# A change to a kernel

A Trainium2 kernel in raw Bass. Each change is traced through the code before it is run; then its result is given, and at the end why.

## The inputs

From the reference program:

~~~python
kernel_name = 'mk_prb_d1_jaxref_r8_ec2a3d'
~~~

The reference program's inputs, by name, type and shape:

~~~text
L0_attn_x: float32 [32, 256, 128]
L0_attn_w_down_q: float32 [64, 128]
L0_attn_w_down_kv: float32 [64, 128]
L0_attn_w_up_q: float32 [1024, 64]
L0_attn_w_up_k: float32 [1024, 64]
L0_attn_w_up_v: float32 [1024, 64]
L0_attn_w_out: float32 [128, 1024]
L0_attn_ln_scale: float32 [128]
L0_attn_ln_bias: float32 [128]
L0_ffn_W_fc: float32 [512, 128]
L0_ffn_W_proj: float32 [128, 512]
~~~

## The kernel

This version passes the check below. Parts that the changes do not touch are left out, as marked.

~~~python
from contextlib import ExitStack
import numpy as np
import concourse.bass as bass
from concourse import mybir
F32 = mybir.dt.float32
F32R = mybir.dt.float32r
ALU = mybir.AluOpType
ACT = mybir.ActivationFunctionType
AXIS_X = mybir.AxisListType.X
B, S, D = 32, 256, 128
H, DH, L = 16, 64, 64
F = 512
P = 128
TT = S // P
PAIRS = H // 2
STEPS = B * PAIRS
UNROLL = 2
BODY = UNROLL * PAIRS
FC = F // P
# ... lines 20 to 23 left out
CHUNKS = PAIRS // 2
# ... lines 25 to 27 left out
def done(n):
    return n + 1 + HEAD
def outside(n, end):
    return isinstance(n, int) and not 0 <= n < end
LAST = B - 1
def is_last(b):
    return isinstance(b, int) and b == LAST
def spike_levels():
    f = np.float32
# ... lines 37 to 44 left out
    for k in range(NUM_STEPS):
        low, high = np.array([0.0, 4.0], f).view(np.int32)
        while high - low > 1:
            mid = np.int32((int(low) + int(high)) // 2)
# ... lines 49 to 55 stand in the diff
            return ctx.enter_context(nc.sbuf_tensor(name, shape, dt))
        def pb(name, shape):
            return ctx.enter_context(nc.psum_tensor(name, shape, F32))
        def sem(name):
            return ctx.enter_context(nc.semaphore(name))
        turned = sb("turned", [P, 2, Q, GROUP, S])
# ... lines 62 to 68 stand in the diff
        wup_lo = sb("wup_lo", [P, 2, H * DH], F32R)
        wdown_sb = sb("wdown_sb", [P, 2 * L])
        wkv_sb = sb("wkv_sb", [P, L])
        wvo_sb = sb("wvo_sb", [P, PAIRS, D])
        ln_sb = sb("ln_sb", [P, 2])
        wfc_sb = sb("wfc_sb", [P, F])
        wproj_sb = sb("wproj_sb", [P, FC, D])
        rope_sb = sb("rope_sb", [P, 2, 2, S])
        cos_sb, sin_sb = rope_sb[:, 0, :, :], rope_sb[:, 1, :, :]
        ident_sb = sb("ident_sb", [P, P])
        minus_half = sb("minus_half", [P, 2, TT])
        x_sb = sb("x_sb", [P, 2, TT, D])
        xn_sb = sb("xn_sb", [P, 2, TT, D])
        z_sb = sb("z_sb", [P, TT, D])
        stats = sb("stats", [P, TT, 6])
        moments = sb("moments", [P, TT, 2])
        neg_mean = sb("neg_mean", [P, TT])
        var_eps = sb("var_eps", [P, 2, TT])
        rstd = sb("rstd", [P, 2, TT])
        shift = sb("shift", [P, 2, TT])
        h_t = sb("h_t", [P, 2, S])
        xn_t = sb("xn_t", [P, 2, S])
        latent = sb("latent", [P, 2, 2, S], F32R)
        ckv = sb("ckv", [P, 2, TT, L])
        relu_sb = sb("relu_sb", [P, FC, S])
        count = sb("count", [P, 2, S])
        acc_t = sb("acc_t", [P, S])
        early = sb("early", [P, 2, TT, D])
        resid = sb("resid", [P, 2, TT * D])
        out_sb = sb("out_sb", [P, 2, TT, D])
        raw = sb("raw", [P, 2, 2, 2, S])
        partner = sb("partner", [P, 2, 2, 2, S])
# ... lines 101 to 113 stand in the diff
        ps_a = pb("ps_a", [P, 512])
        ps_b = pb("ps_b", [P, 512])
        levels = spike_levels()
        w_input, w_up, w_rope, w_later = sem("w_input"), sem("w_up"), sem("w_rope"), sem("w_later")
        x_loaded = [sem(f"x_loaded{i}") for i in range(2)]
        stored = [sem(f"stored{i}") for i in range(2)]
        setup_dve = sem("setup_dve")
        setup_pool = sem("setup_pool")
        setup_pe = sem("setup_pe")
        setup_act = sem("setup_act")
        dve_waited, pool_waited, sp_waited, act_waited = (sem("dve_waited"), sem("pool_waited"), sem("sp_waited"),
                                                          sem("act_waited"))
        up_ready = sem("up_ready")
        cos_ready, raw_ready, sin_ready = sem("cos_ready"), sem("raw_ready"), sem("sin_ready")
# ... lines 128 to 136 stand in the diff
        moved = [sem(f"moved{i}") for i in range(2)]
        copied = [sem(f"copied{i}") for i in range(2)]
        u_ready = sem("u_ready")
        u_evac = sem("u_evac")
        stats_ready, moments_ready = sem("stats_ready"), sem("moments_ready")
        eps_ready, rstd_ready, shift_ready = sem("eps_ready"), sem("rstd_ready"), sem("shift_ready")
        xn_ready, z_ready = sem("xn_ready"), sem("z_ready")
        tr_ready, tr_evac = sem("tr_ready"), sem("tr_evac")
        cc_ready = sem("cc_ready")
        latent_hi, latent_split = sem("latent_hi"), sem("latent_split")
        ckv_mm, ckv_ready = sem("ckv_mm"), sem("ckv_ready")
        fc_ready, relu_done, sq_done = sem("fc_ready"), sem("relu_done"), sem("sq_done")
        y_ready = sem("y_ready")
        res_ready = sem("res_ready")
        lif = sem("lif")
        final_done = sem("final_done")
        last_norm, last_out = sem("last_norm"), sem("last_out")
# ... lines 154 to 166 stand in the diff
                eng.sem_inc(s, HEAD)
        input_loads = [(ident_sb[:, :], ident), (wdown_sb[:, :], wdown), (ln_sb[:, :], ln_cols)]
# ... lines 169 to 175 stand in the diff
        x_v = x.rearrange("b (t p) d -> b p t d", p=P)
        out_v = out.rearrange("b (t p) d -> b p t d", p=P)
        block = ctx.enter_context(nc.Block())
        def run(eng, prologue, step):
# ... lines 180 to 184 left out
            with eng.Fori(1, B // UNROLL - 2) as i:
                for s in range(BODY):
                    step(i, s)
            for last in (B // UNROLL - 2, B // UNROLL - 1):
# ... lines 189 to 192 left out
        def _(sp):
            def load_x(n, par):
                sp.dma_start(x_sb[:, par, :, :], x_v[n]).then_inc(x_loaded[par], 16)
            def store(b, par):
                sp.wait_ge(final_done, done(b))
                sp.dma_start(out_v[b], out_sb[:, par, :, :]).then_inc(stored[par], 16)
            def move(g, s, rows_of):
                par = (s // GROUP) % 2
                sp.wait_ge(turn_done, done(g))
                sp.sem_inc(sp_waited, 1)
                sp.wait_ge(u_ready, done(g - 2 * GROUP))
                for rows in rows_of:
                    for block_of in range(Q):
                        sp.dma_start(gathered[32 * block_of:32 * block_of + 32, par, rows, :, :, :, :, :],
                                     turned[32 * rows:32 * rows + 32, par, block_of, :, :]).then_inc(moved[par], 16)
            def exchange(g, s):
                duo = s // 2
                sp.wait_ge(rope_done, done(g - 4))
                sp.sem_inc(sp_waited, 1)
                sp.wait_ge(raw_ready, done(g))
                for odd in range(2):
                    sp.dma_start(partner[1 - odd::2, duo % 2, :, :, :], raw[odd::2, duo % 2, :, :, :])\
                        .then_inc(swapped[duo % 2], 16)
# ... lines 216 to 221 stand in the diff
                    sp.dma_start(dst, src).then_inc(w_input, 16)
                for dst, src in up_loads:
                    sp.dma_start(dst, src).then_inc(w_up, 16)
                load_x(1, 1)
                for dst, src in rope_loads:
                    sp.dma_start(dst, src).then_inc(w_rope, 16)
                for dst, src in later_loads:
                    sp.dma_start(dst, src).then_inc(w_later, 16)
            def step(i, s):
                g, b0, p = i * BODY + s, s // PAIRS, s % PAIRS
                b, turn = i * UNROLL + b0, LEAD["turn"]
                if p == 0 and not outside(b + 1, B) and not outside(b + 3, B):
                    sp.wait_ge(res_ready, done(b + 1))
                    load_x(b + 3, 1 - b0)
                if (s + turn) % GROUP == GROUP - 1 and not outside(g + turn, STEPS):
# ... lines 237 to 242 stand in the diff
                if p == 3:
                    if not outside(b - 2, B):
                        store(b - 2, b0)
                    if not outside(b, B):
                        sp.wait_ge(res_ready, done(b))
                        keep_residual(b0)
            run(sp, prologue, step)
            for b in (B - 2, B - 1):
                store(b, b % 2)
            for par in range(2):
                sp.wait_ge(stored[par], 16 * (B // 2) + 16)
        @block.tensor
        def _(pe):
            def project(g, s, i):
                if s % PAIRS == 0:
                    pe.wait_ge(latent_split, done(i * UNROLL + s // PAIRS))
                pe.wait_ge(cos_ready, done(g - 1))
                cols = slice((s % PAIRS) * P, (s % PAIRS + 1) * P)
                for which in range(2):
                    bank, rhs = ps_qk[:, which, :], latent[:, (s // PAIRS) % 2, which, :]
# ... lines 263 to 265 left out
            def scores(g, s):
                pe.wait_ge(rope_done, done(g))
                pe.wait_ge(exp_done, done(g - 2))
                for t in range(TT):
                    for h in range(2):
                        rows = slice(h * DH, (h + 1) * DH)
                        last = nc.tensor.matmul(ps_s[:, s % 2, h, t, :], qk[rows, s % 4, 0, t * P:(t + 1) * P],
                                                qk[rows, s % 4, 1, :], start=True, stop=True)
# ... lines 274 to 280 stand in the diff
                if s % PAIRS == 0:
                    pe.wait_ge(ckv_ready, done(i * UNROLL + s // PAIRS))
                for kt in range(TT):
                    for h in range(2):
                        last = nc.tensor.matmul(
                            ps_u[h * L:(h + 1) * L, 0:S], ckv[:, (s // PAIRS) % 2, kt, :],
                            gathered[:, (s // GROUP) % 2, :, s % GROUP, h, kt, :, :].rearrange("p i t r -> p t i r"),
                            start=(kt == 0), stop=(kt == TT - 1))
                last.then_inc(u_ready, 1)
            def transpose_inputs(n, par):
                pe.wait_ge(latent_split, done(n - 1))
                pe.wait_ge(xn_ready, done(n))
                pe.wait_ge(z_ready, done(n))
                pe.wait_ge(relu_done, done(2 * (n - 2) + 1))
                for src, at in ((z_sb[:, :, :], 0), (xn_sb[:, par, :, :], S)):
                    for t in range(TT):
                        last = nc.tensor.transpose(ps_a[:, at + t * P:at + (t + 1) * P], src[:, t, :], ident_sb[:, :])
                last.then_inc(tr_ready, 1)
            def latents(n, par):
                pe.wait_ge(tr_evac, done(n))
                nc.tensor.matmul(ps_a[:, 0:S], wdown_sb[:, :], h_t[:, par, :], start=True, stop=True).then_inc(cc_ready, 1)
            def latents_by_token(n, par):
                if isinstance(n, int) and n == 0:
                    pe.wait_ge(w_rope, ROPE_LOADED)
                pe.wait_ge(relu_done, done(2 * (n - 1) + 1))
# ... lines 306 to 309 left out
            def ffn_in(n, half, par):
                if isinstance(n, int) and n == 0:
                    pe.wait_ge(w_later, LATER_LOADED)
                if half == 0:
# ... lines 314 to 316 left out
                    pe.wait_ge(ckv_ready, done(n))
                else:
                    pe.wait_ge(relu_done, done(2 * n))
                for j in range(2):
                    c = 2 * half + j
                    last = nc.tensor.matmul(ps_a[:, j * S:(j + 1) * S], wfc_sb[:, c * P:(c + 1) * P], xn_t[:, par, :],
                                            start=True, stop=True)
                last.then_inc(fc_ready, 1)
            def ffn_out(n, half):
                if half == 0:
                    if not outside(n + 2, B):
                        pe.wait_ge(latent_split, done(n + 2))
                    elif not outside(n + 1, B):
                        pe.wait_ge(ckv_ready, done(n + 1))
                pe.wait_ge(sq_done, done(2 * n + half))
                for j in range(2):
                    c = 2 * half + j
                    last = nc.tensor.matmul(ps_a[:, 0:S], wproj_sb[:, c, :], relu_sb[:, c, :],
# ... lines 335 to 368 stand in the diff
                pe.wait_ge(last_norm, c + 1)
                for pair in (2 * c, 2 * c + 1):
                    last = nc.tensor.matmul(ps_a[:, 0:S], wvo_sb[:, pair, :], u_sb[:, par, pair, :],
                                            start=(pair == 0), stop=(pair == PAIRS - 1))
# ... lines 373 to 379 stand in the diff
                                            start=(pair == 0), stop=(pair == PAIRS - 1))
                last.then_inc(out_part, 1)
            def transpose_sum(b):
                if is_last(b):
                    pe.wait_ge(final_done, done(b - 1))
                pe.wait_ge(acc_ready, done(b))
                for t in range(TT):
                    last = nc.tensor.transpose(ps_b[:, t * D:(t + 1) * D], acc_t[:, t * P:(t + 1) * P], ident_sb[:, :])
                last.then_inc(fin_ready, 1)
            def value_by_output():
                pe.wait_ge(w_later, LATER_LOADED)
                for half in range(2):
                    for j in range(PAIRS // 2):
                        pair = half * PAIRS // 2 + j
                        for h in range(2):
                            rows = slice(h * DH, (h + 1) * DH)
                            last = nc.tensor.matmul((ps_u, ps_b)[half][h * L:(h + 1) * L, j * D:(j + 1) * D],
                                                    wv_sb[rows, pair, :], wo_sb[rows, pair, :],
# ... lines 398 to 415 stand in the diff
                if p == 0:
                    if not outside(b + 2, B):
# ... lines 418 to 432 stand in the diff
                start_counters(pe, "pe")
                pe.wait_ge(w_input, INPUT_LOADED)
                transpose_inputs(0, 0)
                latents(0, 0)
            def step(i, s):
                g, b0, p = i * BODY + s, s // PAIRS, s % PAIRS
                b = i * UNROLL + b0
                if not outside(g + LEAD["scores"], STEPS):
                    scores(g + LEAD["scores"], s + LEAD["scores"])
                if not outside(g + LEAD["project"], STEPS):
                    project(g + LEAD["project"], s + LEAD["project"], i)
                extras(b, b0, p)
                if not outside(g, STEPS):
# ... lines 446 to 453 stand in the diff
            def exponentials(g, s, i):
                act.wait_ge(max_ready, done(g))
                act.wait_ge(turn_done, done(g - 2))
                bpar, pair = (s // PAIRS) % 2, s % PAIRS
                if pair == 0:
                    act.wait_ge(rden_ready, done(i * UNROLL + s // PAIRS - 2))
                for h in range(2):
                    for t in range(TT):
                        last = nc.scalar.activation(
# ... lines 463 to 469 stand in the diff
                act.wait_ge(up_ready, done(g))
                if s % 2 == 0 and not outside(g - 4, STEPS):
                    act.wait_ge(swapped[duo % 2], (i * (BODY // 4) + duo // 2) * 32)
                nc.scalar.copy(raw[:, duo % 2, s % 2, :, :], ps_qk[:, :, :]).then_inc(raw_ready, 1)
            def copy_u(g, s, i):
                act.wait_ge(u_ready, done(g))
                b, pair = i * UNROLL + s // PAIRS, s % PAIRS
# ... lines 477 to 486 stand in the diff
                nc.scalar.activation(relu_sb[:, c, :], relu_sb[:, c, :], ACT.Square).then_inc(sq_done, 1)
            def normalise(n, par, which):
                act.wait_ge(shift_ready, done(n))
                if which == 0:
                    act.wait_ge(res_ready, done(n - 2))
                    dst, ready = xn_sb[:, par, :, :], xn_ready
                else:
                    act.wait_ge(tr_ready, done(n - 1))
                    dst, ready = z_sb[:, :, :], z_ready
                for t in range(TT):
# ... lines 497 to 499 left out
            def copy_inputs(n, par):
                act.wait_ge(tr_ready, done(n))
                act.wait_ge(w_input, INPUT_LOADED)
                nc.scalar.activation(h_t[:, par, :], ps_a[:, 0:S], ACT.Identity, bias=ln_sb[:, 1:2], scale=ln_sb[:, 0:1])
                nc.scalar.copy(xn_t[:, par, :], ps_a[:, S:2 * S]).then_inc(tr_evac, 1)
            def lead_latents(n, par):
                act.wait_ge(cc_ready, done(n))
                act.wait_ge(ckv_mm, done(n - 1))
                for which in range(2):
                    rows = slice(which * L, (which + 1) * L)
                    last = nc.scalar.copy(latent[rows, par, which, :], ps_a[rows, 0:S])
                last.then_inc(latent_hi, 1)
            def copy_latents(n, par):
                act.wait_ge(ckv_mm, done(n))
                nc.scalar.copy(ckv[:, par, :, :], ps_a[:, S:S + TT * L].rearrange("p (t l) -> p t l", t=TT))\
                    .then_inc(ckv_ready, 1)
            def relu(n, half):
# ... lines 517 to 532 stand in the diff
                act.sem_inc(act_waited, 1)
                act.wait_ge(u_ready, done(STEPS - 1 - 2 * GROUP))
                for block_of in range(Q):
                    act.dma_start(gathered[32 * block_of:32 * block_of + 32, par, rows, :, :, :, :, :],
# ... lines 537 to 543 stand in the diff
            def prologue():
                start_counters(act, "act")
                for which in range(2):
                    normalise(0, 0, which)
                copy_inputs(0, 0)
                lead_latents(0, 0)
# ... lines 550 to 571 stand in the diff
                    if not outside(b + 1, B):
                        copy_latents(b + 1, 1 - b0)
                if not outside(b + 1, B) and p in (5, 6):
                    relu(b + 1, p - 5)
                if not outside(b + 3, B):
                    if p in (4, 5):
                        normalise(b + 3, 1 - b0, p - 4)
                    elif p == 7:
                        copy_inputs(b + 3, 1 - b0)
                if p > 0 and not outside(g, STEPS):
                    copy_u(g, s, i)
                if p in (6, 7) and not outside(b + 1, B):
                    square(b + 1, p - 6)
                if is_last(b) and p < 2:
# ... lines 586 to 588 left out
        def _(dve):
            def rotate(g, s):
                dve.wait_ge(raw_ready, done(g))
                dve.wait_ge(s_ready, done(g - 4))
                nc.vector.tensor_tensor(qk[:, s % 4, :, :], ps_qk[:, :, :], cos_sb, ALU.mult).then_inc(cos_ready, 1)
            def row_max(g, s):
                dve.wait_ge(s_ready, done(g))
                dve.wait_ge(exp_done, done(g - 2))
                nc.vector.tensor_reduce(neg_max[:, s % 2, :, :], ps_s[:, s % 2, :, :, :], AXIS_X, ALU.max,
                                        negate=True).then_inc(max_ready, 1)
            def turn(g, s, i):
# ... lines 600 to 616 stand in the diff
                dve.wait_ge(x_loaded[par], 16 * (i + 1))
                for t in range(TT):
                    last = nc.vector.bn_stats(stats[:, t, :], x_sb[:, par, t, :])
                last.then_inc(stats_ready, 1)
                dve.wait_ge(stats_ready, done(n))
                dve.wait_ge(shift_ready, done(n - 1))
                dve.sem_inc(dve_waited, 1)
                for t in range(TT):
                    last = nc.vector.bn_aggr(moments[:, t, :], stats[:, t, :])
                last.then_inc(moments_ready, 1)
            def split_latents(n, par):
                dve.wait_ge(latent_hi, done(n))
                dve.wait_ge(ckv_ready, done(n - 1))
                for which in range(2):
                    rows, other = slice(which * L, (which + 1) * L), slice((1 - which) * L, (2 - which) * L)
                    last = nc.vector.tensor_tensor(latent[other, par, which, :], ps_a[rows, 0:S],
                                                   latent[rows, par, which, :].bitcast(F32), ALU.subtract)
                last.then_inc(latent_split, 1)
            def integrate(b, par, k):
                if k == 0:
                    dve.wait_ge(y_ready, done(b))
                    dve.wait_ge(acc_ready, done(b - 2))
                    ins = nc.vector.tensor_scalar(count[:, par, :], ps_a[:, 0:S], levels[0], None, ALU.is_gt)
                else:
                    dve.wait_ge(lif, done(b * LIF_OPS + k - 1))
# ... lines 642 to 652 stand in the diff
                else:
                    dve.wait_ge(out_part, done(CHUNKS * b + CHUNKS - 1))
                dve.wait_ge(lif, done(b * LIF_OPS + LIF_OPS - 1))
                dve.wait_ge(fin_ready, done(b - 1))
                nc.vector.scalar_tensor_tensor(acc_t[:, :], count[:, par, :], 1.0 / NUM_STEPS,
                                               (ps_a if is_last(b) else ps_b)[:, 0:S],
# ... lines 659 to 666 stand in the diff
                nc.vector.tensor_tensor(out_sb[:, par, :, :].rearrange("p t d -> p (t d)"), ps_b[:, 0:TT * D],
                                        resid[:, par, :], ALU.add).then_inc(final_done, 1)
            def prologue():
                start_counters(dve, "dve")
                for par in range(2):
                    dve.sem_inc(stored[par], 16)
                moments_of(0, 0, 0)
                dve.wait_ge(w_up, UP_LOADED)
                nc.vector.tensor_copy(wup_hi[:, :, :], wup_raw).then_inc(setup_dve, 1)
# ... lines 676 to 682 stand in the diff
            def step(i, s):
# ... lines 684 to 690 stand in the diff
                    row_max(g + LEAD["scores"], s + LEAD["scores"])
                if p == 7 and not outside(b - 1, B):
                    add_spikes(b - 1, 1 - b0)
                if not outside(g + LEAD["turn"], STEPS):
                    turn(g + LEAD["turn"], s + LEAD["turn"], i)
                if not outside(g + LEAD["project"], STEPS):
                    rotate(g + LEAD["project"], s + LEAD["project"])
                if p == 1 and not outside(b + 2, B):
                    split_latents(b + 2, b0)
                elif p == 2 and not outside(b + 3, B) and not outside(b + 1, B):
                    moments_of(b + 3, 1 - b0, i + 1 + b0)
                if not outside(b, B):
                    if p == 3:
                        for k in (0, 1):
                            integrate(b, b0, k)
# ... lines 706 to 721 stand in the diff
            run(dve, prologue, step)
        @block.gpsimd
        def _(pool):
            def add_rotated(g, s, i):
# ... lines 726 to 728 left out
                nc.gpsimd.tensor_tensor(other, other, sin_sb, ALU.mult).then_inc(sin_ready, 1)
                pool.wait_ge(sin_ready, done(g))
                pool.wait_ge(cos_ready, done(g))
                nc.gpsimd.tensor_tensor(qk[:, s % 4, :, :], qk[:, s % 4, :, :], other, ALU.add).then_inc(rope_done, 1)
            def inverse_std(n):
                pool.wait_ge(moments_ready, done(n))
                pool.wait_ge(shift_ready, done(n - 1))
                pool.sem_inc(pool_waited, 1)
                nc.gpsimd.tensor_scalar(var_eps[:, 0, :], moments[:, :, 1], LN_EPS, None, ALU.add)
                nc.gpsimd.tensor_scalar(var_eps[:, 1, :], moments[:, :, 1], 1.0 + LN_EPS, LN_EPS * LN_EPS,
                                        ALU.mult, ALU.add)
                nc.gpsimd.tensor_scalar(neg_mean[:, :], moments[:, :, 0], -1.0, None, ALU.mult).then_inc(eps_ready, 1)
                pool.wait_ge(eps_ready, done(n))
                pool.wait_ge(z_ready, done(n - 1))
                nc.gpsimd.tensor_tensor(rstd[:, :, :], var_eps[:, :, :], minus_half[:, :, :], ALU.pow)\
                    .then_inc(rstd_ready, 1)
                pool.wait_ge(rstd_ready, done(n))
                nc.gpsimd.tensor_tensor(shift[:, :, :], rstd[:, :, :],
                                        neg_mean[:, :].unsqueeze(1).to_broadcast([P, 2, TT]), ALU.mult)\
                    .then_inc(shift_ready, 1)
            def residual(n, par, i):
                pool.wait_ge(tr_ready, done(n))
                if not outside(n - 2, B):
# ... lines 752 to 772 stand in the diff
                pool.wait_ge(setup_pool, 1)
                inverse_std(0)
                inverse_std(1)
                pool.wait_ge(w_rope, ROPE_LOADED)
# ... lines 777 to 790 stand in the diff
def rope_tables():
    base = 10000.0
    inv_freq = 1.0 / base ** (np.arange(0, DH, 2, dtype=np.float32) / DH)
    freqs = np.outer(np.arange(S, dtype=np.float32), inv_freq)
    cos = np.concatenate([np.cos(freqs), np.cos(freqs)], -1)[:, ::2]
    sin = np.concatenate([np.sin(freqs), np.sin(freqs)], -1)[:, ::2]
    d = np.arange(P) % DH
    sign = np.where(d % 2 == 0, -1.0, 1.0).astype(np.float32)[:, None]
# ... lines 799 to 811 stand in the diff
    a = {k.replace("L0_", ""): np.asarray(v) for k, v in inputs.items()}
    dq, dkv = a["attn_w_down_q"].T, a["attn_w_down_kv"].T
    arrays = {
        "x": a["attn_x"],
        "wup": np.stack([a["attn_w_up_q"].T, a["attn_w_up_k"].T], 1),
        "wdown": np.concatenate([dq, dkv], 1),
        "wkv_t": dkv,
        "wv": a["attn_w_up_v"].reshape(PAIRS, P, L).transpose(1, 0, 2),
        "wo_t": a["attn_w_out"].T.reshape(PAIRS, P, D).transpose(1, 0, 2),
        "ln_cols": np.stack([a["attn_ln_scale"], a["attn_ln_bias"]], 1),
        "wfc_t": a["ffn_W_fc"].T,
# ... lines 823 to 829 stand in the diff
    for name, v in arrays.items():
        v = np.ascontiguousarray(v)
        ins[f"in_{name}"] = v
        args.append(nc.dram_tensor(f"in_{name}", v.shape, mybir.dt.from_np(v.dtype), kind="ExternalInput").ap())
    args.append(nc.dram_tensor("out", (B, S, D), F32, kind="ExternalOutput").ap())
    build(nc, *args)
    r = _run(nc, [ins], core_ids=[0])
    return r.results[0]["out"]
~~~

## The check

Each version is built for the chip and then run in the instruction-level simulator with its race detector on. The run must end, and the outputs must be finite and agree with the reference within bounds. A version can fail by a data race, a semaphore race, a deadlock, NaN or inf, wrong values, a read of memory that it has not written, or a refusal by the build. The simulator fills memory that was never written with NaN and refuses most reads of bytes that still belong to an earlier tile.

## Change 1, to the kernel above

~~~diff
--- before.py
+++ after.py
@@ -49,7 +49,7 @@
             low, high = (mid, high) if count(mid.view(f)) <= k else (low, mid)
         levels.append(float(np.int32(low).view(f)))
     return levels
-def build(nc, x, wup, wdown, wkv_t, wv, wo_t, ln_cols, wfc_t, wproj_t, rope, ident, sel, out):
+def build(nc, x, wup, wdown, wkv_t, wv, wo_t, ln_cols, wfc_t, wproj_t, rope, ident, out):
     ctx = ExitStack()
     with ctx:
         def sb(name, shape, dt=F32):
@@ -62,7 +62,6 @@
         gathered = sb("gathered", [P, 2, Q, GROUP, 2, 2, TT, 32])
         spare = [turned[:, c, :, :, :].rearrange("p q g s -> p (q g s)") for c in range(2)]
         wup_raw = spare[0][:, 0:2 * H * DH].rearrange("p (w c) -> p w c", w=2)
-        sel_raw = spare[1][:, 0:PAIRS * P].rearrange("p (j c) -> p j c", j=PAIRS)
         wv_sb = spare[1][:, 1024:1024 + PAIRS * L].rearrange("p (j c) -> p j c", j=PAIRS)
         wo_sb = spare[1][:, 2048:2048 + PAIRS * D].rearrange("p (j c) -> p j c", j=PAIRS)
         wup_hi = sb("wup_hi", [P, 2, H * DH], F32R)
@@ -101,13 +100,12 @@
         qk = sb("qk", [P, 4, 2, S])
         neg_max = sb("neg_max", [P, 2, 2, TT])
         den = sb("den", [P, 2, TT, H])
-        rden = sb("rden", [P, TT, H])
-        rden_hl = sb("rden_hl", [P, TT, P], F32R)
-        rden_t = sb("rden_t", [P, S], F32R)
-        sel_sb = sb("sel_sb", [P, PAIRS, P], F32R)
+        rden = sb("rden", [P, TT * H])
+        rden_t = sb("rden_t", [P, 32])
         prob = sb("prob", [P, 2, Q, 2, 2, TT, 32])
         u_sb = sb("u_sb", [P, 2, PAIRS, S])
-        spread = sb("spread", [P, 2, 2, S])
+        spread = sb("spread", [P, PAIRS, S])
+        rows_out = nc.dram_tensor("rows_out", (2, H, S), F32, kind="Internal").ap()
         ps_qk = pb("ps_qk", [P, 2, S])
         ps_s = pb("ps_s", [P, 2, 2, TT, S])
         ps_u = pb("ps_u", [P, 512])
@@ -128,9 +126,10 @@
         swapped = [sem(f"swapped{i}") for i in range(2)]
         rope_done = sem("rope_done")
         s_ready, max_ready, exp_done = sem("s_ready"), sem("max_ready"), sem("exp_done")
-        rden_ready, rden_hi, rden_split = sem("rden_ready"), sem("rden_hi"), sem("rden_split")
-        rt_ready, rt_evac = sem("rt_ready"), sem("rt_evac")
-        bc_ready, bc_evac, u_norm = sem("bc_ready"), sem("bc_evac"), sem("u_norm")
+        rden_ready, rows_ready = sem("rden_ready"), sem("rows_ready")
+        rows_kept = [sem(f"rows_kept{i}") for i in range(2)]
+        spread_in = [sem(f"spread_in{i}") for i in range(2)]
+        u_norm = sem("u_norm")
         out_part = sem("out_part")
         acc_ready, fin_ready = sem("acc_ready"), sem("fin_ready")
         turn_done = sem("turn_done")
@@ -154,13 +153,12 @@
         LIF_OPS = NUM_STEPS
         by_engine = {
             "pe": [up_ready, s_ready, u_ready, tr_ready, cc_ready, ckv_mm, fc_ready, y_ready,
-                   rt_ready, bc_ready, out_part, fin_ready],
-            "dve": [cos_ready, max_ready, turn_done, rden_ready, stats_ready, moments_ready,
+                   out_part, fin_ready],
+            "dve": [cos_ready, max_ready, turn_done, rden_ready, rows_ready, stats_ready, moments_ready,
                     latent_split, lif, acc_ready, final_done],
-            "act": [u_evac, raw_ready, exp_done, tr_evac, ckv_ready, relu_done, rt_evac,
-                    xn_ready, z_ready, latent_hi, bc_evac, sq_done],
-            "pool": [sin_ready, rope_done, eps_ready, rstd_ready, shift_ready, u_norm, res_ready,
-                     rden_hi, rden_split],
+            "act": [u_evac, raw_ready, exp_done, tr_evac, ckv_ready, relu_done,
+                    xn_ready, z_ready, latent_hi, sq_done],
+            "pool": [sin_ready, rope_done, eps_ready, rstd_ready, shift_ready, u_norm, res_ready],
         }
         def start_counters(eng, who):
             for s in by_engine[who]:
@@ -169,7 +167,7 @@
         up_loads = [(wup_raw[0:L, :, :], wup), (wup_raw[L:P, :, :], wup)]
         rope_loads = [(rope_sb[:, :, :, :], rope), (wkv_sb[:, :], wkv_t)]
         later_loads = [
-            (wv_sb, wv), (wo_sb, wo_t), (sel_raw, sel), (wfc_sb[:, :], wfc_t), (wproj_sb[:, :, :], wproj_t),
+            (wv_sb, wv), (wo_sb, wo_t), (wfc_sb[:, :], wfc_t), (wproj_sb[:, :, :], wproj_t),
         ]
         INPUT_LOADED, UP_LOADED, ROPE_LOADED = 16 * len(input_loads), 16 * len(up_loads), 16 * len(rope_loads)
         LATER_LOADED = 16 * len(later_loads)
@@ -216,6 +214,21 @@
             def keep_residual(par):
                 sp.dma_start(resid[:, par, :], early[:, par, :, :].rearrange("p t d -> p (t d)"))\
                     .then_inc(copied[par], 16)
+            def keep_rows(b, par, i):
+                sp.wait_ge(rows_ready, done(b))
+                if not outside(b - 2, B):
+                    sp.sem_inc(sp_waited, 1)
+                    sp.wait_ge(spread_in[par], 32 * i)
+                sp.dma_start(rows_out[par].rearrange("h (t q c) -> q t h c", t=TT, c=32),
+                             rden_t[:, :].rearrange("(q t h) c -> q t h c", t=TT, h=H)).then_inc(rows_kept[par], 16)
+            def spread_rows(b, par, i):
+                sp.wait_ge(rows_kept[par], 16 * (i + 1))
+                sp.sem_inc(sp_waited, 1)
+                sp.wait_ge(u_norm, done(CHUNKS * (b - 1) + CHUNKS - 1))
+                for h in range(2):
+                    sp.dma_start(spread[h * L:(h + 1) * L, :, :].rearrange("p j s -> p (j s)"),
+                                 rows_out[par, h * PAIRS:(h + 1) * PAIRS, :].rearrange("j s -> (j s)").unsqueeze(0)
+                                 .to_broadcast([L, PAIRS * S])).then_inc(spread_in[par], 16)
             def prologue():
                 load_x(0, 0)
                 for dst, src in input_loads:
@@ -237,6 +250,11 @@
                     move(g + turn, s + turn, (0,))
                 if (s + LEAD["project"]) % 2 == 1 and not outside(g + LEAD["project"], STEPS):
                     exchange(g + LEAD["project"], s + LEAD["project"])
+                if not outside(b, B):
+                    if p == 4:
+                        keep_rows(b, b0, i)
+                    elif p == 6:
+                        spread_rows(b, b0, i)
                 if (s + turn) % GROUP == 0 and not outside(g + turn - 1, STEPS):
                     move(g + turn - 1, s + turn - 1,
                          (1,) if isinstance(g, int) and g + turn == STEPS else (1, 2, 3))
@@ -274,7 +292,7 @@
                 last.then_inc(s_ready, 1)
             def weigh_latents(g, s, i):
                 if isinstance(g, int) and g == 0:
-                    pe.wait_ge(setup_act, 2)
+                    pe.wait_ge(setup_act, 1)
                 if s % GROUP == 0:
                     pe.wait_ge(moved[(s // GROUP) % 2], (i * (BODY // GROUP // 2) + s // GROUP // 2 + 1) * 16 * Q * Q)
                 pe.wait_ge(u_evac, done(g - 1))
@@ -335,34 +353,6 @@
                                             start=(c == 0), stop=(c == FC - 1))
                 if half == 1:
                     last.then_inc(y_ready, 1)
-            def transpose_rden(b):
-                pe.wait_ge(rden_split, done(b))
-                pe.wait_ge(acc_ready, done(b - 1))
-                for t in range(TT):
-                    last = nc.tensor.transpose(ps_b[:, S + t * P:S + (t + 1) * P], rden_hl[:, t, :].bitcast(F32), ident_sb[:, :])
-                last.then_inc(rt_ready, 1)
-            def broadcast_rden(b, c):
-                pe.wait_ge(rt_evac, done(b))
-                if c > 0:
-                    pe.wait_ge(bc_evac, done(CHUNKS * b + c - 1))
-                for j in range(2):
-                    last = nc.tensor.matmul(ps_b[:, j * S:(j + 1) * S], sel_sb[:, 2 * c + j, :], rden_t[:, :],
-                                            start=True, stop=True)
-                last.then_inc(bc_ready, 1)
-            def transpose_last_rden(b):
-                pe.wait_ge(rden_split, done(b))
-                pe.wait_ge(cos_ready, done(STEPS - 1))
-                for t in range(TT):
-                    last = nc.tensor.transpose(ps_qk[:, 0, t * P:(t + 1) * P], rden_hl[:, t, :].bitcast(F32), ident_sb[:, :])
-                last.then_inc(rt_ready, 1)
-            def broadcast_last_rden(b):
-                pe.wait_ge(rt_evac, done(b))
-                pe.wait_ge(exp_done, done(STEPS - 1))
-                for c in range(CHUNKS):
-                    for j in range(2):
-                        last = nc.tensor.matmul(ps_s[:, c // 2, c % 2, j, :], sel_sb[:, 2 * c + j, :], rden_t[:, :],
-                                                start=True, stop=True)
-                    last.then_inc(bc_ready, 1)
             def last_attention_out(b, c, par):
                 if c == 0:
                     pe.wait_ge(lif, done(b * LIF_OPS + LIF_OPS - 1))
@@ -373,7 +363,7 @@
                 last.then_inc(last_out, 1)
             def attention_out(b, c, par):
                 if c == 0:
-                    pe.wait_ge(bc_evac, done(CHUNKS * b + CHUNKS - 1))
+                    pe.wait_ge(final_done, done(b - 1))
                 pe.wait_ge(u_norm, done(CHUNKS * b + c))
                 for pair in (2 * c, 2 * c + 1):
                     last = nc.tensor.matmul(ps_b[:, 0:S], wvo_sb[:, pair, :], u_sb[:, par, pair, :],
@@ -398,18 +388,10 @@
                                                     start=True, stop=True)
                 last.then_inc(setup_pe, 1)
             def extras(b, b0, p):
-                if not outside(b - 1, LAST) and p >= 4:
-                    attention_out(b - 1, p - 4, 1 - b0)
                 if is_last(b):
-                    if p == 2:
-                        transpose_last_rden(b)
-                    elif p == 5:
-                        broadcast_last_rden(b)
-                    elif p == 6:
-                        last_attention_out(b, 0, b0)
-                        last_attention_out(b, 1, b0)
-                    elif p == 7:
-                        last_attention_out(b, 2, b0)
+                    if p == 7:
+                        for c in range(3):
+                            last_attention_out(b, c, b0)
                 elif is_last(b - 1):
                     last_attention_out(b - 1, 3, 1 - b0)
                     transpose_sum(b - 1)
@@ -418,15 +400,15 @@
                         latents(b + 2, b0)
                     if not outside(b + 1, B):
                         latents_by_token(b + 1, 1 - b0)
-                if p < 4 and not outside(b - 1, LAST):
-                    broadcast_rden(b - 1, p)
                 if not outside(b, B) and p in (2, 3):
                     ffn_out(b, p - 2)
+                if not outside(b - 1, LAST) and p in (1, 4, 6):
+                    for c in {1: (0,), 4: (1, 2), 6: (3,)}[p]:
+                        attention_out(b - 1, c, 1 - b0)
                 if not outside(b + 1, B) and p in (5, 6):
                     ffn_in(b + 1, p - 5, 1 - b0)
-                if p == 7:
-                    if not outside(b + 3, B):
-                        transpose_inputs(b + 3, 1 - b0)
+                if p == 7 and not outside(b + 3, B):
+                    transpose_inputs(b + 3, 1 - b0)
                 if p == 7 and isinstance(b, int) and b == -2:
                     value_by_output()
             def prologue():
@@ -446,8 +428,6 @@
                     weigh_latents(g, s, i)
                 if p == 7 and not outside(b - 1, B):
                     transpose_sum(b - 1)
-                if p == 7 and not outside(b, LAST):
-                    transpose_rden(b)
             run(pe, prologue, step)
         @block.scalar
         def _(act):
@@ -463,7 +443,7 @@
                             prob[:, s % 2, :, h, :, t, :].rearrange("p j k c -> p k j c"),
                             ps_s[:, s % 2, h, t, :].rearrange("p (k j c) -> p k j c", k=2, j=Q), ACT.Exp,
                             bias=neg_max[:, s % 2, h, t:t + 1],
-                            accum_out=den[:, bpar, t, 2 * pair + h:2 * pair + h + 1])
+                            accum_out=den[:, bpar, t, h * PAIRS + pair:h * PAIRS + pair + 1])
                 last.then_inc(exp_done, 1)
             def copy_projected(g, s, i):
                 duo = s // 2
@@ -477,10 +457,6 @@
                 if pair % 2 == 0 and not outside(b - 2, B):
                     act.wait_ge(out_part, done(CHUNKS * (b - 2) + pair // 2))
                 nc.scalar.copy(u_sb[:, (s // PAIRS) % 2, pair, :], ps_u[:, 0:S]).then_inc(u_evac, 1)
-            def copy_spread(b, c):
-                act.wait_ge(bc_ready, done(CHUNKS * b + c))
-                act.wait_ge(u_norm, done(CHUNKS * b + c - 2))
-                nc.scalar.copy(spread[:, c % 2, :, :], ps_b[:, :].rearrange("p (j s) -> p j s", j=2)).then_inc(bc_evac, 1)
             def square(n, half):
                 act.wait_ge(relu_done, done(2 * n + half))
                 c = slice(2 * half, 2 * half + 2)
@@ -517,16 +493,6 @@
                 act.wait_ge(fc_ready, done(2 * n + half))
                 nc.scalar.activation(relu_sb[:, 2 * half:2 * half + 2, :],
                                      ps_a[:, :].rearrange("p (c s) -> p c s", c=2), ACT.Relu).then_inc(relu_done, 1)
-            def copy_rden(b):
-                act.wait_ge(rt_ready, done(b))
-                act.wait_ge(final_done, done(b - 1))
-                if not outside(b - 1, B):
-                    act.wait_ge(bc_ready, done(CHUNKS * (b - 1) + CHUNKS - 1))
-                nc.scalar.copy(rden_t[:, :], ps_b[:, S:2 * S]).then_inc(rt_evac, 1)
-            def copy_last_rden(b):
-                act.wait_ge(rt_ready, done(b))
-                act.wait_ge(bc_ready, done(CHUNKS * (b - 1) + CHUNKS - 1))
-                nc.scalar.copy(rden_t[:, :], ps_qk[:, 0, :]).then_inc(rt_evac, 1)
             def move_last(rows):
                 par = ((STEPS - 1) // GROUP) % 2
                 act.wait_ge(turn_done, done(STEPS - 1))
@@ -537,7 +503,6 @@
                                   turned[32 * rows:32 * rows + 32, par, block_of, :, :]).then_inc(moved[par], 16)
             def copy_value_by_output():
                 act.wait_ge(setup_pe, 1)
-                nc.scalar.copy(sel_sb[:, :, :], sel_raw).then_inc(setup_act, 1)
                 nc.scalar.copy(wvo_sb[:, 0:PAIRS // 2, :], ps_u[:, :].rearrange("p (j d) -> p j d", d=D))
                 nc.scalar.copy(wvo_sb[:, PAIRS // 2:PAIRS, :],
                                ps_b[:, :].rearrange("p (j d) -> p j d", d=D)).then_inc(setup_act, 1)
@@ -550,22 +515,14 @@
             def step(i, s):
                 g, b0, p = i * BODY + s, s // PAIRS, s % PAIRS
                 b = i * UNROLL + b0
-                if p == 0 and not outside(b - 1, LAST):
-                    copy_rden(b - 1)
-                if is_last(b) and p == 4:
-                    copy_last_rden(b)
                 if not outside(g + LEAD["project"], STEPS):
                     copy_projected(g + LEAD["project"], s + LEAD["project"], i)
-                if p in (1, 2, 3) and not outside(b - 1, LAST):
-                    copy_spread(b - 1, p)
                 if p == 0 and isinstance(b, int) and b == -1:
                     copy_value_by_output()
                 if not outside(g + LEAD["scores"], STEPS):
                     exponentials(g + LEAD["scores"], s + LEAD["scores"], i)
                 if p == 0 and not outside(g, STEPS):
                     copy_u(g, s, i)
-                if p == 0 and not outside(b - 1, LAST):
-                    copy_spread(b - 1, 0)
                 if p == 0:
                     if not outside(b + 2, B):
                         lead_latents(b + 2, b0)
@@ -600,17 +557,22 @@
                 par = (s // GROUP) % 2
                 dve.wait_ge(exp_done, done(g))
                 if isinstance(g, int) and g == GROUP:
-                    dve.wait_ge(setup_act, 1)
+                    dve.wait_ge(setup_pe, 1)
                 if s % GROUP == 0 and not outside(g - 2 * GROUP, STEPS):
                     dve.wait_ge(moved[par], (i * (BODY // GROUP // 2) + s // GROUP // 2) * 16 * Q * Q)
                     dve.sem_inc(dve_waited, 1)
                 nc.vector.transpose(turned[:, par, :, s % GROUP, :],
                                     prob[:, s % 2, :, :, :, :, :].rearrange("p j h k t c -> p j (h k t c)"))\
                     .then_inc(turn_done, 1)
-            def invert_sums(b, b0):
+            def invert_sums(b, b0, i):
                 dve.wait_ge(exp_done, done(PAIRS * b + PAIRS - 1))
-                dve.wait_ge(rden_split, done(b - 1))
-                nc.vector.reciprocal(rden[:, :, :], den[:, b0, :, :]).then_inc(rden_ready, 1)
+                nc.vector.reciprocal(rden[:, :], den[:, b0, :, :].rearrange("p t h -> p (t h)")).then_inc(rden_ready, 1)
+                dve.wait_ge(rden_ready, done(b))
+                if not outside(b - 1, B):
+                    dve.sem_inc(dve_waited, 1)
+                    dve.wait_ge(rows_kept[1 - b0], 16 * (i + b0))
+                    dve.sem_inc(dve_waited, 1)
+                nc.vector.transpose(rden_t[:, :], rden[:, :]).then_inc(rows_ready, 1)
             def moments_of(n, par, i):
                 dve.wait_ge(moments_ready, done(n - 1))
                 dve.sem_inc(dve_waited, 1)
@@ -642,11 +604,12 @@
                     ins = nc.vector.scalar_tensor_tensor(count[:, par, :], ps_a[:, 0:S], levels[k],
                                                          count[:, par, :], ALU.is_gt, ALU.add)
                 ins.then_inc(lif, 1)
-            def normalise_last(b, c, par):
-                dve.wait_ge(bc_ready, done(CHUNKS * b + c))
+            def normalise_last(b, c, par, i):
+                dve.wait_ge(spread_in[par], 32 * (i + 1))
+                dve.sem_inc(dve_waited, 1)
                 dve.wait_ge(u_evac, done(PAIRS * b + 2 * c + 1))
                 two = u_sb[:, par, 2 * c:2 * c + 2, :]
-                nc.vector.tensor_tensor(two, two, ps_s[:, c // 2, c % 2, :, :], ALU.mult).then_inc(last_norm, 1)
+                nc.vector.tensor_tensor(two, two, spread[:, 2 * c:2 * c + 2, :], ALU.mult).then_inc(last_norm, 1)
             def add_spikes(b, par):
                 if is_last(b):
                     dve.wait_ge(last_out, CHUNKS)
@@ -659,8 +622,6 @@
                                                ALU.mult, ALU.add).then_inc(acc_ready, 1)
             def finish(b, par, i):
                 dve.wait_ge(fin_ready, done(b))
-                if not outside(b + 1, B):
-                    dve.wait_ge(rt_ready, done(b + 1))
                 dve.wait_ge(copied[par], 16 * (i + 1))
                 dve.sem_inc(dve_waited, 1)
                 dve.wait_ge(stored[par], 16 * (i + 1))
@@ -676,7 +637,6 @@
                 dve.wait_ge(setup_dve, 1)
                 nc.vector.tensor_tensor(wup_lo[:, :, :], wup_raw, wup_hi[:, :, :].bitcast(F32),
                                         ALU.subtract).then_inc(setup_dve, 1)
-                nc.vector.memset(rden_hl[:, :, :].bitcast(F32), 0.0)
                 split_latents(0, 0)
                 moments_of(1, 1, 0)
                 dve.wait_ge(w_rope, ROPE_LOADED)
@@ -684,7 +644,7 @@
                 g, b0, p = i * BODY + s, s // PAIRS, s % PAIRS
                 b = i * UNROLL + b0
                 if p == 0 and is_last(b - 1):
-                    normalise_last(b - 1, 3, 1 - b0)
+                    normalise_last(b - 1, 3, 1 - b0, i - 1)
                 if p == 0 and not outside(b - 2, B):
                     finish(b - 2, b0, i - 1)
                 if not outside(g + LEAD["scores"], STEPS):
@@ -706,16 +666,14 @@
                     elif p == 4:
                         for k in (2, 3, 4):
                             integrate(b, b0, k)
-                        if not is_last(b):
-                            invert_sums(b, b0)
+                if p == 0 and not outside(b, B):
+                    invert_sums(b, b0, i)
                 if is_last(b):
-                    if p == 0:
-                        invert_sums(b, b0)
-                    elif p == 5:
-                        normalise_last(b, 0, b0)
-                        normalise_last(b, 1, b0)
-                    elif p == 6:
-                        normalise_last(b, 2, b0)
+                    if p == 6:
+                        for c in range(2):
+                            normalise_last(b, c, b0, i)
+                    elif p == 7:
+                        normalise_last(b, 2, b0, i)
                 elif is_last(b - 1):
                     add_spikes(b - 1, 1 - b0)
                     finish(b - 1, 1 - b0, i - 1)
@@ -752,21 +710,12 @@
                     pool.wait_ge(copied[par], 16 * i)
                 nc.gpsimd.tensor_tensor(early[:, par, :, :], x_sb[:, par, :, :], xn_sb[:, par, :, :], ALU.add)\
                     .then_inc(res_ready, 1)
-            def split_sums(b):
-                pool.wait_ge(rden_ready, done(b))
-                pool.wait_ge(rt_ready, done(b - 1))
-                pool.sem_inc(pool_waited, 1)
-                high = rden_hl[:, :, 0:H]
-                nc.gpsimd.tensor_copy(high, rden[:, :, :]).then_inc(rden_hi, 1)
-                pool.wait_ge(rden_hi, done(b))
-                nc.gpsimd.tensor_tensor(rden_hl[:, :, H:2 * H], rden[:, :, :], high.bitcast(F32), ALU.subtract)\
-                    .then_inc(rden_split, 1)
-            def normalise_u(b, c, par):
-                pool.wait_ge(bc_evac, done(CHUNKS * b + c))
+            def normalise_u(b, c, par, i):
+                pool.wait_ge(spread_in[par], 32 * (i + 1 - par))
                 pool.sem_inc(pool_waited, 1)
                 pool.wait_ge(u_evac, done(PAIRS * b + 2 * c + 1))
                 two = u_sb[:, par, 2 * c:2 * c + 2, :]
-                nc.gpsimd.tensor_tensor(two, two, spread[:, c % 2, :, :], ALU.mult).then_inc(u_norm, 1)
+                nc.gpsimd.tensor_tensor(two, two, spread[:, 2 * c:2 * c + 2, :], ALU.mult).then_inc(u_norm, 1)
             def prologue():
                 start_counters(pool, "pool")
                 nc.gpsimd.memset(minus_half[:, :, :], -0.5).then_inc(setup_pool, 1)
@@ -777,14 +726,12 @@
             def step(i, s):
                 g, b0, p = i * BODY + s, s // PAIRS, s % PAIRS
                 b = i * UNROLL + b0
-                if p == (1 if is_last(b) else 5) and not outside(b, B):
-                    split_sums(b)
                 if not outside(g + LEAD["rope"], STEPS):
                     add_rotated(g + LEAD["rope"], s + LEAD["rope"], i)
                 if p == 3 and not outside(b + 3, B) and not outside(b + 1, B):
                     inverse_std(b + 3)
-                if p in (1, 2, 4, 5) and not outside(b - 1, LAST):
-                    normalise_u(b - 1, {1: 0, 2: 1, 4: 2, 5: 3}[p], 1 - b0)
+                if p in (0, 1, 2, 4) and not outside(b - 1, LAST):
+                    normalise_u(b - 1, {0: 0, 1: 1, 2: 2, 4: 3}[p], 1 - b0, i)
                 if p == 6 and not outside(b + 2, B):
                     residual(b + 2, b0, i + 1)
             run(pool, prologue, step)
@@ -799,13 +746,6 @@
     one = np.stack([cos[:, d // 2].T, sin[:, d // 2].T * sign], 1).astype(np.float32)
     scale = np.float32(1.0 / np.sqrt(DH))
     return np.ascontiguousarray(np.stack([one * scale, one], 2))
-def head_selectors():
-    sel = np.zeros((P, PAIRS, P), np.float32)
-    for pair in range(PAIRS):
-        for h in range(2):
-            for part in range(2):
-                sel[part * H + 2 * pair + h, pair, h * L:(h + 1) * L] = 1.0
-    return sel
 def kernel(**inputs):
     import concourse.bacc as _bacc
     from concourse.bass_utils import run_bass_kernel_spmd as _run
@@ -823,7 +763,6 @@
         "wproj_t": a["ffn_W_proj"].T.reshape(FC, P, D).transpose(1, 0, 2),
         "rope": rope_tables(),
         "ident": np.eye(P, dtype=np.float32),
-        "sel": head_selectors(),
     }
     nc = _bacc.Bacc("TRN2", target_bir_lowering=False, num_devices=1)
     ins, args = {}, []
~~~

### Trace

1. Hunks in order.
- `sel`, `sel_raw`, `sel_sb`, `head_selectors` removed; `later_loads` goes from 5 to 4 entries, and `LATER_LOADED` uses `len`.
- `rden` becomes [P,32], `rden_t` [P,32], `spread` [P,8,256]; new DRAM `rows_out` (2,16,256).
- Semaphores `rows_ready`, `rows_kept[2]`, `spread_in[2]` replace the `rden_split`/`rt_*`/`bc_*` family.
- SP gains `keep_rows` (p 4) and `spread_rows` (p 6).
- PE loses the rden transposes and broadcasts; `attention_out` moves to p 1, 4, 6 and starts on `final_done`; last-batch output moves to p 7; `setup_act` count is 1.
- loses `copy_rden`, `copy_spread` and `copy_last_rden`; `accum_out` column becomes `h*PAIRS+pair`.
- DVE: `turn` waits `setup_pe`; `invert_sums` at p 0 adds a transpose; `normalise_last` reads `spread`; `finish` drops `rt_ready`; the memset goes.
- Pool loses `split_sums`; `normalise_u` moves to p 0, 1, 2, 4.

2. Space and layout. `spread` grows 4 KiB per partition, while `sel_sb` returns 4 KiB and `rden_hl`/`rden_t` about 2 KiB more, so the total shrinks. The DVE transpose works on 32×32 blocks, as the Trainium skill's VectorE page says: partition 32q+j, column c of `rden_t` gets `rden[32q+c, j]` with j = 16t+h. Source order `(q t h) c` is therefore token 128t+32q+c of head row h. The destination `h (t q c) -> q t h c` puts it there. Head row 8h+pair matches `accum_out`, and `spread[h*L:(h+1)*L]` takes rows 8h..8h+7, matching u_sb's halves and pairs. Every byte of `rden_t` is written.

3. Is the source view `rden_t[:, :].rearrange("(q t h) c -> q t h c")` legal? Its t and h dims step 16 and 1 partitions behind dim q. The skill's DMA page warns that an SBUF-side pattern whose non-leading dim steps whole partitions builds but mis-addresses on the chip. Here, unlike the page's example `(k p) f -> p k f`, the split is in order and collapses exactly to 128 partitions × 32. Whether the builder collapses it, or the simulator walks it flat, no printed line shows. This remains a risk: a literal row-only walk would run 16·32 elements along past the tensor.

4. Can `invert_sums(b)` at p 0 deadlock? It waits `exp_done, done(8b+7)`. The old code already called it at p 0 for b=31, which needed `row_max` and `turn` far enough ahead by that point; leads are constant, so a middle b=10 has `row_max(87)` issued before it, in step 79. ACT's earlier `copy_projected` needs `project`, whose `cos_ready(g-1)` comes from the previous DVE step. `latent_split(b+2)` is issued at p 1, ahead of need. `rows_kept[1-b0]` comes from SP at p 4 of b-1. No cycle appears.

5. Counts. b=20: i=10, b0=0; b-1=19 has par 1 and has kept 10 times: `16*(i+b0)`=160. b=21: par 0 kept 11 times: 16·11=176. `keep_rows(20)` waits `spread_in[0]`≥320, ten earlier spreads of two DMAs. `spread_rows(20)` waits `rows_kept[0]`≥176. Pool in step 20 normalises 19, par 1: 32·(10+1−1)=320; in step 21 batch 20, par 0: 352. Last: b=31, i=15 gives 512 in `normalise_last`, and step 32 passes i−1=15. First: b=0 skips `spread_in`, and `u_norm, done(-1)` is met by HEAD. All agree.

6. Buffer reuse. `spread` is single: `spread_rows(b)` waits `u_norm` for chunk 3 of b-1, which Pool issues at p 4 before SP's p 6. `rows_out[par]` is rewritten only after b-2's two reads land. `rden_t` is rewritten only after `rows_kept` of b-1. Can `reciprocal(b)` overwrite `rden` while transpose(b-1) reads it? It waits `exp_done(8b+7)`, which follows `max_ready(8b+7)`, produced after that transpose on a queue the skill calls strict FIFO. The RAW from reciprocal to transpose is covered by `rden_ready`.

7. Can a semaphore be raised early? `spread_in[par]` next rises at b+2, after `u_norm` of b+1, which follows Pool's wait for b. `rows_kept[par]` next rises after `rows_ready(b+2)`, behind DVE's wait. Both waits require full multiples of 16.

8. ps_b without the `bc_evac` waits. `finish(b-1)` reads columns 0:256 and raises `final_done(b-1)`; `attention_out(b,0)` waits exactly that. Chunks at p 1, 4, 6 have no other ps_b matmul between them; `transpose_sum` at p 7 waits `acc_ready`, after the DVE read. The ACT readers of ps_b are gone apart from setup, which precedes.

9. Removed setup waits. `turn` at g=GROUP overwrites wv/wo in turned[:,1]; `setup_pe` follows the last PE read of them, and MATMULs complete in order. `weigh_latents` at g=0 waits `setup_act`≥1, now the second wvo copy, after both PSUM reads.

10. Schedule elsewhere. Pool chunks at p 0, 1, 2, 4 feed PE at p 1, 4, 4, 6. Batch 31: `normalise_last` c=2 at p 7 needs `u_evac(253)`, copied at p 5; PE at p 7 waits `last_norm` 1 to 3. DVE's `add_spikes(30)` at p 7 needs `out_part` from PE p 6. `copy_u(b)` waits `out_part` of b-2, issued in step b-1. No circle. ps_a for the last output still waits the last `lif`.

11. Weighing. Counts, reuse and order all close. The riskiest new access is the partition-split DMA read of `rden_t`: its partition order collapses to a plain 128×32 walk, and `rows_ready` orders it, but its lowering is not visible. The forecast is a pass, with that pattern the main doubt.

Verdict before the run: it passes the check (chance of passing: 70 in 100).

### Result

The version was refused by the build.

~~~text
AssertionError: Cannot rearrange SBTensorHandle or PSumTensorHandle across different partitions
  line 267, in _: run(sp, prologue, step)
  line 182, in run: step(0, s)
  line 255, in step: keep_rows(b, b0, i)
  line 223, in keep_rows: rden_t[:, :].rearrange("(q t h) c -> q t h c", t=TT, h=H)).then_inc(rows_kept[par], 16)
~~~

## Trying a fix

Step 3 doubted this view: in `keep_rows` the builder refuses `rden_t[:, :].rearrange("(q t h) c -> q t h c")`, which splits partitions. A repair needs plain partition slices of 16 rows against slices of `rows_out`: eight DMAs, so both `rows_kept` waits count 128 per batch.

~~~diff
--- before.py
+++ after.py
@@ -220,8 +220,11 @@
                     sp.sem_inc(sp_waited, 1)
                     sp.wait_ge(spread_in[par], 32 * i)
-                sp.dma_start(rows_out[par].rearrange("h (t q c) -> q t h c", t=TT, c=32),
-                             rden_t[:, :].rearrange("(q t h) c -> q t h c", t=TT, h=H)).then_inc(rows_kept[par], 16)
+                for q in range(P // 32):
+                    for t in range(TT):
+                        row, col = 32 * q + H * t, P * t + 32 * q
+                        sp.dma_start(rows_out[par, :, col:col + 32], rden_t[row:row + H, :])\
+                            .then_inc(rows_kept[par], 16)
             def spread_rows(b, par, i):
-                sp.wait_ge(rows_kept[par], 16 * (i + 1))
+                sp.wait_ge(rows_kept[par], 128 * (i + 1))
                 sp.sem_inc(sp_waited, 1)
                 sp.wait_ge(u_norm, done(CHUNKS * (b - 1) + CHUNKS - 1))
@@ -571,5 +574,5 @@
                 if not outside(b - 1, B):
                     dve.sem_inc(dve_waited, 1)
-                    dve.wait_ge(rows_kept[1 - b0], 16 * (i + b0))
+                    dve.wait_ge(rows_kept[1 - b0], 128 * (i + b0))
                     dve.sem_inc(dve_waited, 1)
                 nc.vector.transpose(rden_t[:, :], rden[:, :]).then_inc(rows_ready, 1)
~~~

Each source is now a partition slice and each destination a 16 by 32 block of `rows_out`, so no view splits partitions, and the eight blocks cover all 128 rows once. Both waits on `rows_kept` take 8·16 per batch and still ask for the full count. The remaining risk is a fault that the refusal hid: the broadcast read from `rows_out`, the `invert_sums` wait at p 0, or a race over `spread`. Chance of passing: 72 in 100.

The patched version passed the check.

The run confirms that the patched version builds and passes; it was not run on a chip. The patch cures the fault for the check and keeps the detour through `rows_out`, giving up the single DMA per batch for eight. "A repair needs plain partition slices of 16 rows" is too narrow: an unsplit `rden_t[:, :]` is legal too, if the layout of `rows_out` lets the DRAM side match it.

## Why change 1 failed

The deciding rule comes from the message: the builder lets no rearrange of an `SBTensorHandle` or `PSumTensorHandle` split its partition axis, flat in arithmetic or not. The SBUF and DMA pages of the Trainium skill state the matching one: partitions come from dim 0 alone. Before the change no DMA read `rden_t`; ACT wrote it and TensorE read it, both as `rden_t[:, :]`, with the partition axis whole.

On a chip. The build refuses this version, so no program exists and nothing reaches a chip.

The trace in hindsight. Step 3 quoted the right line and left it open: "collapses exactly to 128 partitions × 32. Whether the builder collapses it ... no printed line shows." The page it cited should have weighed more: t and h are later dims that step 16 partitions and 1 partition, and later dims may not select partitions.

The printed code offers a contrast. The on-chip rearranges of `early`, `prob`, `out_sb`, `gathered` and `den` keep `p` alone in front. `x_v` does split an axis, `(t p)`, but of a DRAM tensor. Among the printed lines only the new one splits an on-chip partition axis.

Step 11 then set `rows_ready` beside this doubt, which bears on order and not on whether the operand is legal. Step 2 verified the element map, which the patched version keeps, and said nothing of the operand's form. The byte counts in step 2 recount correctly, and so do the semaphore counts in step 5 for one DMA per batch; the patched version raises those of `rows_kept` eightfold.

To carry over. When a change adds a `rearrange` of an SBUF or PSUM tensor, for a DMA or for any other operand, check that it leaves the partition axis whole. If a DMA needs a regrouping, see whether the DRAM side can carry it, or split the transfer into several DMAs over partition slices and recount every wait on their semaphore.
